# A change to a kernel

A Trainium2 kernel in raw Bass. Each change is traced through the code before it is run; then its result is given, and at the end why.

## The inputs

From the reference program:

~~~python
kernel_name = 'mk_adaln_attn_ffn_d1_seqx_r4_0b67e6'
~~~

The reference program's inputs, by name, type and shape:

~~~text
x: float32 [32, 64, 512]
itok_B_0_7: int32 [32]
fside_8xS_0: float32 [8, 64]
itok_B_0_6: int32 [32]
L0_cond_weights: float32 [8, 64, 64]
L0_attn_in_proj_w: float32 [2048, 512]
L0_attn_conv1d_w: float32 [1024, 4]
L0_attn_x_proj_w: float32 [160, 1024]
L0_attn_dt_proj_w: float32 [1024, 128]
L0_attn_dt_proj_bias: float32 [1024]
L0_attn_A_log: float32 [1024, 16]
L0_attn_D_param: float32 [1024]
L0_attn_out_proj_w: float32 [512, 1024]
L0_cond2_W: float32 [512, 512]
L0_cond2_A: float32 [8, 16, 512]
L0_cond2_Bm: float32 [8, 512, 16]
L0_cond2_scalings: float32 [8]
L0_ffn_gate_w: float32 [16, 512]
L0_ffn_expert_up_w: float32 [16, 704, 512]
L0_ffn_expert_down_w: float32 [16, 512, 352]
L0_ffn_shared_up_w: float32 [1408, 512]
L0_ffn_shared_down_w: float32 [512, 704]
~~~

## The kernel

This version passes the check below. Parts that the changes do not touch are left out, as marked.

~~~python
from contextlib import ExitStack
import numpy as np
import concourse.bass as bass
from concourse import mybir
from concourse.alu_op_type import AluOpType as ALU
F32, I32 = mybir.dt.float32, mybir.dt.int32
ACT = mybir.ActivationFunctionType
AX = mybir.AxisListType
P = 128
LOG_EXP = "natural_log_exp_and_others"
BATCH, SEQ, DM = 32, 64, 512
TOK = BATCH * SEQ
DIN, NST, RANK, TAPS, SUBJ = 1024, 16, 128, 4, 8
BLK = 512
NBLK = TOK // BLK
BB = BLK // SEQ
TB = BLK // P
KM = DM // P
DT = DIN // P
HALVES = 2
HT = DT // HALVES
STEPS = HALVES * NST
SCANS = STEPS * HT
SUMS = STEPS * TB
RING = 2
BESIDE = [
    [["turn1", "cond0"], ["out0", "dt4"], ["out1"], ["ln4", "out2", "cond1"],
# ... lines 28 to 30 left out
    [["turn0", "x7"], ["z2", "silu1"], ["w0", "z3"], ["rank0", "zsilu0"],
# ... lines 32 to 35 left out
LINE = [pieces for half in BESIDE for pieces in half]
ROWS = BATCH + 2 * BB
CONDS = BB // RING
AHEAD = [f"cond{c}" for c in range(CONDS)] + [f"x{e}" for e in range(DT)] + [
    "silu0", "silu1", "rank0", "rank1", "dt0", "ln0", "bc0", "bc1", "dt1", "ln1", "ct", "dt2", "ln2", "dt3", "ln3"]
AFTER = ["turn1"] + [f"out{i}" for i in range(2 * KM)] + ["xa"] + [
# ... lines 42 to 51 left out
BANKS = 2
BODY = [piece for pieces in LINE for piece in pieces]
def runs(j, piece):
    name, i = name_and_number(piece)
    if j == 0 and (piece == "turn1" or name in OF_LAST_BLOCK):
# ... lines 57 to 60 left out
class Use:
    def __init__(self, uses, by_act):
        self.by_act = by_act
        self.bank = len(uses) % BANKS
        self.last = uses[-BANKS] if len(uses) >= BANKS else None
        uses.append(self)
    def filled(self, full, emptied):
        self.number = full
        self.place = emptied
SECTIONS = [("ahead", 0, AHEAD)]
SECTIONS += [("body", j, [piece for piece in BODY if runs(j, piece)]) for j in range(NBLK)]
SECTIONS += [("after", NBLK, AFTER)]
def uses_by_piece():
    uses, of = [], {}
    full, emptied = 0, {True: 0, False: 0}
    for section, j, pieces in SECTIONS:
        for piece in pieces:
# ... lines 78 to 83 left out
            else:
                of[section, j, piece] = [Use(uses, by_act) for _ in range(HT if name == "turn" else 1)]
# ... lines 86 to 95 left out
class Place:
    def __init__(self, section, j, piece):
        ahead = section == "ahead"
        self.block = 0 if ahead else j + 1 if piece in NEXT else j
        self.uses = USES_OF.get((section, j, piece), [])
        if self.uses:
            use = self.uses[0]
            self.bank = use.bank
            self.full = use.number
            if use.by_act:
# ... lines 106 to 118 stand in the diff
        section, of, piece = STREAM[n - SLOTS]
        if section == "body":
            at = of * STEPS + step_of(piece) + 2
            if at == j * STEPS + m:
                due.append(n)
    return due
ARENA = (("u", DT * BLK), ("delta", DT * BLK), ("h", RING * HT * BLK), ("dbx", HT * BLK), ("xc", DT * BLK),
         ("zs", DT * BLK), ("sp", 2 * RING * BLK))
ARENA_WIDTH = sum(width for _, width in ARENA)
def arena_at(name):
    return sum(width for _, width in ARENA[:[known for known, _ in ARENA].index(name)])
def mamba(nc, ctx, arena, ident, logits, parts, x_pad, itok, cond_w, cond_b, rows_d, in_wT, xp_wT, dt_wT, out_wT, chan, ident_d,
          mix_d, bt_d, x1_d, x2_d, x2T_d):
    NCH = NST + TAPS + 2
    A0, W0, DTB, DSK = 0, NST, NST + TAPS, NST + TAPS + 1
    def sb(name, shape, dt=F32):
        return ctx.enter_context(nc.sbuf_tensor(name, shape, dt))
    def ps(name, shape):
        return ctx.enter_context(nc.psum_tensor(name, shape, F32))
    def sem(name):
        return ctx.enter_context(nc.semaphore(name))
    def in_arena(name, width=None):
        at = arena_at(name)
        return arena[:, at:at + (width or dict(ARENA)[name])]
    wt = sb("wt", [P, SLOTS, KM, P])
    w_xp = sb("w_xp", [P, DT, RANK + 2 * NST])
    w_dt = sb("w_dt", [RANK, DIN])
    b_T = sb("b_T", [NADAPT * LRANK, DM])
# ... lines 147 to 150 left out
    a_neg = sb("a_neg", [P, DT, NST])
# ... lines 152 to 154 left out
    hid = sb("hid", [P, RING, KM, BLK])
    xpad = sb("xpad", [P, RING, BB, SEQ + TAPS - 1])
    skip = sb("skip", [P, DT, BLK])
    rank = sb("rank", [RANK, BLK])
    c_next = sb("c_next", [P, TB, NST])
    c_now = sb("c_now", [P, TB, NST])
    b_all = sb("b_all", [P, RING, BLK])
# ... lines 162 to 172 stand in the diff
    delta = in_arena("delta").rearrange("p (d t) -> p d t", d=DT)
    h = in_arena("h").rearrange("p (s d t) -> p s d t", s=RING, d=HT)
    dbx = in_arena("dbx").rearrange("p (d t) -> p d t", d=HT)
    xc = in_arena("xc").rearrange("p (d t) -> p d t", d=DT)
    zs = in_arena("zs").rearrange("p (d t) -> p d t", d=DT)
    sp_e, sp_w = [in_arena("sp")[:, i * RING * BLK:(i + 1) * RING * BLK].rearrange("p (s t) -> p s t", s=RING)
                  for i in range(2)]
    da = [ps(f"da{i}", [P, BLK]) for i in range(RING)]
    hT = [ps(f"hT{t}", [P, HT * P]) for t in range(TB)]
    banks = [ps(f"bank{i}", [P, BLK]) for i in range(BANKS)]
    const_in = sem("const_in")
    mix_in = sem("mix_in")
    wt_full = [sem(f"wt_full{s}") for s in range(SLOTS)]
# ... lines 186 to 193 left out
    x2_stored = [sem(f"x2_stored{s}") for s in range(RING)]
# ... lines 195 to 207 left out
    bank_full = sem("bank_full")
# ... lines 209 to 217 left out
    delta_step = sem("delta_step")
    u_ready = sem("u_ready")
    da_full = sem("da_full")
    dbx_made = sem("dbx_made")
# ... lines 222 to 230 stand in the diff
    row_w = u[0:ROWS].rearrange("p d t -> p (d t)")[:, 0:SEQ * SEQ]
    x_blk = x_pad.rearrange("(k b) c f -> k b c f", b=BB)
    x_rows = x_pad.rearrange("b c f -> (b c) f").rearrange("(k t p) f -> k t p f", t=TB, p=P)
    x1_rows = x1_d.rearrange("(k t p) f -> k t p f", t=TB, p=P)
    x2_rows = x2_d[0:TOK].rearrange("(k t p) f -> k t p f", t=TB, p=P)
    with nc.Block() as block:
        @block.sync
        def _(sp):
            def load_b(j, m):
# ... lines 240 to 242 left out
                row = bt_d[bass.ds(j, 1), m % NST, :]
                sp.dma_start(b_all[:, m % RING, :], row.broadcast_to([P, BLK])).then_inc(b_full[m % RING], 16)
            def load_tile(n):
                section, j, piece = STREAM[n]
                name, i = name_and_number(piece)
                if n >= SLOTS:
                    sp.wait_ge(bank_full, Place(*STREAM[n - SLOTS]).full + 1)
                if name == "x":
                    tile = in_wT[:, :, i * P:(i + 1) * P]
                elif name == "z":
                    tile = in_wT[:, :, DIN + i * P:DIN + (i + 1) * P]
                elif name == "out":
                    tile = out_wT[:, i % 2 * HT:i % 2 * HT + HT, i // 2 * P:(i // 2 + 1) * P]
                elif name == "xa":
# ... lines 257 to 259 left out
                sp.dma_start(wt[:, n % SLOTS], tile).then_inc(wt_full[n % SLOTS], 16)
# ... lines 261 to 266 left out
            def store_x1(section, j, t):
                sp.wait_ge(act_emptied, Place(section, j, f"xr{t}").act + 1)
                sp.dma_start(x1_rows[j, t], res[:, t, :]).then_inc(x1_stored, 16)
            def store_x2T(section, j):
                sp.wait_ge(act_emptied, Place(section, j, f"w{KM - 1}").act + 1)
                sp.dma_start(x2T_d[j - 1], x2T[:]).then_inc(x2T_stored, 16)
            def store_x2(section, j, t):
                sp.wait_ge(act_emptied, Place(section, j, f"row{t}").act + 1)
                sp.dma_start(x2_rows[j - 1, t], x2_sb[:, t % RING, :]).then_inc(x2_stored[t % RING], 16)
# ... lines 276 to 281 left out
            for n in range(SLOTS):
# ... lines 283 to 287 left out
            sp.dma_start(b_T[:], mix_d["b_T"]).then_inc(mix_in, 16)
# ... lines 289 to 291 left out
            for n in range(SLOTS, SLOTS + DT):
                load_tile(n)
            for j in range(NBLK):
                for m in range(STEPS):
# ... lines 296 to 300 left out
                    for t in range(TB if j else 0):
                        if m == step_of(f"xr{t}") + 2:
                            store_x1("body", j, t)
                    if j and m == step_of(f"w{KM - 1}") + 2:
                        store_x2T("body", j)
                    for t in range(TB if j else 0):
                        if m == step_of(f"row{t}") + 2:
                            store_x2("body", j, t)
# ... lines 309 to 312 left out
            for n in range(SLOTS, len(STREAM)):
                if STREAM[n - SLOTS][0] == "after":
# ... lines 315 to 322 left out
            for s in range(RING):
                sp.wait_ge(x2_stored[s], 16 * TB // RING * NBLK)
        @block.tensor
        def _(pe):
            def take(at, i=0):
                use = at.uses[i]
                if use.last is not None:
                    pe.wait_ge(act_emptied if use.last.by_act else dve_emptied, use.last.place + 1)
                return banks[use.bank]
            def cond(at, c):
# ... lines 333 to 338 left out
                mm.then_inc(bank_full, 1)
            def tile_of(section, j, piece):
                n = TILE_OF[section, j, piece]
                pe.wait_ge(wt_full[n % SLOTS], 16 * (n // SLOTS + 1))
                return wt[:, n % SLOTS]
            def in_proj(section, j, at, piece):
                bank = take(at)
                if piece == "x0":
                    pe.wait_ge(act_emptied, Place(section, j, f"cond{CONDS - 1}").act + 1)
# ... lines 348 to 351 left out
                mm.then_inc(bank_full, 1)
            def rank_proj(at, part):
                bank = banks[at.bank]
                pe.wait_ge(xc_ready, at.block * HALVES + part + 1)
# ... lines 356 to 359 left out
                if part == 1:
                    mm.then_inc(bank_full, 1)
            def bc_proj(at, part):
                bank = banks[at.bank]
                if part == 0:
                    take(at)
                for d in range(part * HT, part * HT + HT):
                    mm = nc.tensor.matmul(bank[0:2 * NST, :], w_xp[:, d, RANK:], xc[:, d, :],
                                          start=(d == 0), stop=(d == DT - 1))
                if part == 1:
                    mm.then_inc(bank_full, 1)
            def turn_bc(section, j, at):
                bank = take(at)
                pe.wait_ge(act_emptied, Place(section, j, "bc0").act + 1)
                for t in range(TB):
                    mm = nc.tensor.matmul(bank[:, t * 2 * NST:(t + 1) * 2 * NST], bc[:, t * P:(t + 1) * P],
                                          ident[0:2 * NST, 0:2 * NST], start=True, stop=True)
                mm.then_inc(bank_full, 1)
            def dt_proj(section, j, at, d):
                bank = take(at)
                if d == 0:
                    pe.wait_ge(act_emptied, Place(section, j, "rank0").act + 1)
# ... lines 382 to 388 stand in the diff
                        mm = nc.tensor.transpose(bank[:, t * P:(t + 1) * P], yacc[:, t, d * P:(d + 1) * P], ident[:])
                    mm.then_inc(bank_full, 1)
            def out_proj(section, j, at, i):
                f, part = divmod(i, 2)
                bank = banks[at.bank]
# ... lines 394 to 401 left out
                if part == 1:
# ... lines 403 to 406 left out
                    mm.then_inc(bank_full, 1)
            def x1_row(section, j, at, t):
                bank = take(at)
                pe.wait_ge(act_emptied, Place(section, j, f"out{2 * KM - 1}").act + 1)
                for k in range(KM):
                    mm = nc.tensor.transpose(bank[:, k * P:(k + 1) * P], x1T[:, k, t * P:(t + 1) * P], ident[:])
                mm.then_inc(bank_full, 1)
            def adapters(section, j, at):
                bank = take(at)
                pe.wait_ge(act_emptied, Place(section, j, f"out{2 * KM - 1}").act + 1)
# ... lines 417 to 419 left out
                mm.then_inc(bank_full, 1)
            def mixed(section, j, at, e):
                bank = take(at)
                w = tile_of(section, j, f"w{e}")
# ... lines 424 to 430 stand in the diff
                for k in range(KM):
                    mm = nc.tensor.transpose(bank[:, k * P:(k + 1) * P], x2T[:, k, t * P:(t + 1) * P], ident[:])
                mm.then_inc(bank_full, 1)
            def gate_logits(section, j, at):
                bank = take(at)
                pe.wait_ge(act_emptied, Place(section, j, f"w{KM - 1}").act + 1)
# ... lines 437 to 440 left out
                mm.then_inc(bank_full, 1)
            def piece_of(section, j, piece):
                at = Place(section, j, piece)
# ... lines 444 to 446 left out
                elif name in ("x", "z"):
                    in_proj(section, j, at, piece)
                elif name == "rank":
                    rank_proj(at, i)
                elif name == "bc":
                    bc_proj(at, i)
                elif name == "ct":
                    turn_bc(section, j, at)
                elif name == "dt":
                    dt_proj(section, j, at, i)
                elif name == "turn":
                    turn(at, i)
                elif name == "out":
                    out_proj(section, j, at, i)
                elif name == "xr":
                    x1_row(section, j, at, i)
                elif name == "xa":
                    adapters(section, j, at)
                elif name == "w":
                    mixed(section, j, at, i)
                elif name == "row":
                    x2_row(section, j, at, i)
                elif name == "lg":
# ... lines 470 to 477 stand in the diff
                    mm.then_inc(hT_full, 1)
            pe.wait_ge(const_in, 32)
            pe.wait_ge(ones_set, 1)
            for piece in AHEAD:
# ... lines 482 to 485 left out
            for j in range(NBLK):
                for m in range(STEPS):
                    mine = [piece for piece in at_step(j, m) if name_and_number(piece)[0] in EMPTIED]
                    for piece in mine[:1]:
                        piece_of("body", j, piece)
                    turn_h(j, m, range(0, TB // 2))
                    for piece in mine[1:]:
                        piece_of("body", j, piece)
# ... lines 494 to 497 left out
        def _(act):
            def load_x(block, c):
                x_rows = x_blk[bass.ds(block + 1, 1), c * RING:(c + 1) * RING].rearrange("o s c f -> c (o s) f")
                act.dma_start(x_in[0:SEQ, :, :], x_rows).then_inc(x_full, 16)
                w_rows = rows_d[bass.ds(block * BB + c * RING, RING)].rearrange("s (c l) -> c s l", l=SEQ)
                act.dma_start(w_sel[:], w_rows).then_inc(x_full, 16)
            def cond(at, c):
                act.wait_ge(bank_full, at.full + 1)
                rows = slice(c * RING * SEQ, (c + 1) * RING * SEQ)
                nc.scalar.copy(hid[:, at.block % RING, :, rows].rearrange("p k (s l) -> p s k l", s=RING),
                               banks[at.bank][:].rearrange("p (s k l) -> p s k l", s=RING, k=KM)).then_inc(act_emptied, 1)
                if c + 1 < CONDS:
                    load_x(at.block, c + 1)
                elif at.block + 1 < NBLK:
                    load_x(at.block + 1, 0)
            def conv_in(section, at, e):
                act.wait_ge(bank_full, at.full + 1)
# ... lines 515 to 521 left out
                rows = banks[at.bank][:].rearrange("p (b l) -> p b l", b=BB)
                nc.scalar.copy(xpad[:, e % RING, :, TAPS - 1:], rows)
                nc.scalar.mul(xc[:, e, :], banks[at.bank][:], ch[:, e, W0 + TAPS - 1:W0 + TAPS]).then_inc(act_emptied, 1)
            def silu_x(at, half):
                mine = slice(half * HT, half * HT + HT)
                act.wait_ge(conv_step, (at.block * DT + half * HT + HT) * (TAPS - 1))
                nc.scalar.activation(xc[:, mine, :], xc[:, mine, :], ACT.Silu).then_inc(xc_ready, 1)
                nc.scalar.preload_act_table_set(LOG_EXP)
            def silu_z(j, half):
                mine = slice(half * HT, half * HT + HT)
                act.wait_ge(act_emptied, Place("body", j, f"z{half * HT + HT - 1}").act + 1)
                nc.scalar.activation(zs[:, mine, :], zs[:, mine, :], ACT.Silu).then_inc(zs_ready, 1)
                nc.scalar.preload_act_table_set(LOG_EXP)
            def skips(j, at, i):
                for e in (2 * i, 2 * i + 1):
                    if i == 0:
                        if j:
                            act.wait_ge(bank_full, Place("body", j, "out7").full + 1)
                        act.wait_ge(xc_ready, (at.block + 1) * HALVES)
                    nc.scalar.mul(skip[:, e, :], xc[:, e, :], ch[:, e, DSK:DSK + 1]).then_inc(skip_ready, 1)
            def rank_out(at):
                act.wait_ge(bank_full, at.full + 1)
                nc.scalar.copy(rank[:], banks[at.bank][:]).then_inc(act_emptied, 1)
            def bc_out(at):
                act.wait_ge(bank_full, at.full + 1)
                act.wait_ge(x1_stored, max(at.block - 1, 0) * 16 * TB)
                nc.scalar.copy(bc, banks[at.bank][0:2 * NST, :]).then_inc(act_emptied, 1)
                act.wait_ge(act_emptied, at.act + 1)
                act.dma_start(bt_d[bass.ds(at.block, 1)].rearrange("o n t -> (o n) t"), bc[0:NST, :]).then_inc(bt_stored, 16)
            def softplus(section, at, d):
                bias = ch[:, d, DTB:DTB + 1]
                s = d % RING
                act.wait_ge(bank_full, at.full + 1)
                if section == "body" or d >= RING:
                    act.wait_ge(corr_ready, at.block * DT + d - RING + 1)
                if section == "body":
                    act.wait_ge(da_full, at.block * SCANS - (SCANS // HALVES if d < HT else 0) + 1)
                nc.scalar.activation(sp_e[:, s, :], banks[at.bank][:], ACT.Abs, bias=bias).then_inc(sp_step, 1)
                nc.scalar.activation(delta[:, d, :], banks[at.bank][:], ACT.Relu, bias=bias).then_inc(act_emptied, 1)
                act.wait_ge(sp_step, at.block * (2 * DT) + 2 * d + 1)
                nc.scalar.activation(sp_e[:, s, :], sp_e[:, s, :], ACT.Exp, scale=-1.0).then_inc(sp_step, 1)
            def log1p(section, at, d):
                s = d % RING
                act.wait_ge(sp_step, at.block * (2 * DT) + 2 * d + 2)
                if section == "body" or d >= RING:
                    act.wait_ge(delta_step, at.block * (2 * DT) + 2 * (d - RING) + 1)
                if section == "body":
                    act.wait_ge(dbx_made, at.block * SCANS + DBX0 - (SCANS // HALVES if d < HT else 0))
                nc.scalar.activation(sp_w[:, s, :], sp_e[:, s, :], ACT.Identity, bias=1.0)
                nc.scalar.activation(u[:, d, :], sp_e[:, s, :], ACT.Ln, bias=1.0).then_inc(sp_ready, 1)
            def z_out(at, e):
                act.wait_ge(bank_full, at.full + 1)
# ... lines 574 to 578 left out
                nc.scalar.copy(zs[:, e, :], banks[at.bank][:]).then_inc(act_emptied, 1)
            def x1_out(at, f):
                act.wait_ge(bank_full, at.full + 1)
                nc.scalar.copy(x1T[:, f, :], banks[at.bank][:]).then_inc(act_emptied, 1)
            def x1_row_out(at, t):
                act.wait_ge(bank_full, at.full + 1)
                nc.scalar.copy(res[:, t, :], banks[at.bank][:]).then_inc(act_emptied, 1)
            def mixed_out(at, e):
                act.wait_ge(bank_full, at.full + 1)
                act.wait_ge(x2T_stored, 16 * (at.block - 1))
                nc.scalar.copy(x2T[:, e, :], banks[at.bank][:]).then_inc(act_emptied, 1)
            def x2_row_out(at, t):
                act.wait_ge(bank_full, at.full + 1)
                act.wait_ge(x2_stored[t % RING], 16 * (TB // RING * (at.block - 1) + t // RING))
                nc.scalar.copy(x2_sb[:, t % RING, :], banks[at.bank][:]).then_inc(act_emptied, 1)
            def logits_out(at):
                act.wait_ge(bank_full, at.full + 1)
                nc.scalar.copy(logits[:, at.block - 1].rearrange("p t e -> p (t e)"), banks[at.bank][:, 0:TB * EXP]) \
                    .then_inc(act_emptied, 1)
            def piece_of(section, j, piece):
                at = Place(section, j, piece)
# ... lines 600 to 602 left out
                elif name == "x":
                    conv_in(section, at, i)
                elif name == "silu":
                    silu_x(at, i)
                elif name == "zsilu":
                    silu_z(j, i)
                elif name == "skip":
                    skips(j, at, i)
                elif name == "rank" and i == 1:
                    rank_out(at)
                elif name == "bc" and i == 1:
                    bc_out(at)
                elif name == "dt":
                    softplus(section, at, i)
                elif name == "ln":
                    log1p(section, at, i)
                elif name == "z":
                    z_out(at, i)
                elif name == "out" and i % 2:
                    x1_out(at, i // 2)
                elif name == "xr":
                    x1_row_out(at, i)
                elif name == "w":
                    mixed_out(at, i)
                elif name == "row":
                    x2_row_out(at, i)
                elif name == "lg":
                    logits_out(at)
            def decay(j, g, n, i):
                m = g * NST + n
                d = g * HT + i
                if n == 0:
                    act.wait_ge(delta_step, j * (2 * DT) + 2 * d + 2)
                act.wait_ge(scan_done, j * SCANS + HT * m + i + 1 + SCAN0 - RING)
                rows = delta[:, d, :].rearrange("p (b l) -> p b l", b=BB)
# ... lines 638 to 643 stand in the diff
            nc.scalar.activation(a_neg[:], ch[:, :, A0:A0 + NST], ACT.Exp).then_inc(a_step, 1)
            act.wait_ge(a_step, 1)
            nc.scalar.mul(a_neg[:], a_neg[:], -1.0).then_inc(a_step, 1)
            act.wait_ge(rows_stored, 32)
            load_x(0, 0)
            act.wait_ge(set_up, N_SET)
            act.wait_ge(a_step, 2)
            for piece in AHEAD:
                piece_of("ahead", 0, piece)
            for j in range(NBLK):
# ... lines 654 to 659 stand in the diff
                                piece_of("body", j, piece)
            for piece in AFTER:
                if name_and_number(piece)[0] not in EMPTIED_BY_DVE:
                    piece_of("after", NBLK, piece)
            act.wait_ge(act_emptied, Place("after", NBLK, "lg").act + 1)
# ... lines 665 to 667 left out
        def _(dve):
            def conv(at, e):
                dve.wait_ge(act_emptied, at.act + 1)
                out = xc[:, e, :].rearrange("p (b l) -> p b l", b=BB)
                for k in range(TAPS - 1):
                    if k:
                        dve.wait_ge(conv_step, at.block * ((TAPS - 1) * DT) + (TAPS - 1) * e + k)
                    nc.vector.scalar_tensor_tensor(out=out, in0=xpad[:, e % RING, :, k:k + SEQ],
                                                   scalar=ch[:, e, W0 + k:W0 + k + 1], in1=out,
                                                   op0=ALU.mult, op1=ALU.add).then_inc(conv_step, 1)
            def correct(at, d):
                s = d % RING
                dve.wait_ge(sp_ready, at.block * DT + d + 1)
                nc.vector.scalar_tensor_tensor(out=sp_w[:, s, :], in0=sp_w[:, s, :], scalar=-1.0, in1=sp_e[:, s, :],
                                               op0=ALU.add, op1=ALU.subtract, reverse1=True).then_inc(corr_ready, 1)
            def c_out(section, at):
                dve.wait_ge(bank_full, at.full + 1)
                if section == "body":
                    dve.wait_ge(c_copied, at.block)
                both = banks[at.bank][:, 0:TB * 2 * NST].rearrange("p (t n) -> p t n", t=TB)
                nc.vector.tensor_copy(c_next[:], both[:, :, NST:]).then_inc(dve_emptied, 1)
            def make_u(at, d):
                dve.wait_ge(delta_step, at.block * (2 * DT) + 2 * d + 2)
                dve.wait_ge(xc_ready, at.block * HALVES + d // HT + 1)
                nc.vector.tensor_tensor(u[:, d, :], delta[:, d, :], xc[:, d, :], ALU.mult).then_inc(u_ready, 1)
            def add_skip(at, half, i):
                d = half * HT + i
                dve.wait_ge(skip_ready, at.block * DT + (0 if half else d + 1) + SKIP0)
                dve.wait_ge(bank_full, at.full + i + 1)
                nc.vector.tensor_tensor(skip[:, d, :], banks[at.uses[i].bank][:], skip[:, d, :], ALU.add).then_inc(dve_emptied, 1)
                if half:
                    dve.wait_ge(zs_ready, at.block * HALVES)
                    dve.wait_ge(dve_emptied, at.dve + i + 1)
                    nc.vector.tensor_tensor(skip[:, d, :], skip[:, d, :], zs[:, d, :], ALU.mult).then_inc(y_ready[1], 1)
# ... lines 702 to 709 stand in the diff
                dve.wait_ge(mix_in, 16 * MIX_CONSTS)
                nc.vector.tensor_copy(ids_f, ids_i).then_inc(mask_step, 1)
                dve.wait_ge(mask_step, 1)
                nc.vector.tensor_scalar(mask[:], ids_f, row_scale[:, 0:1], row_scale[:, 1:2], ALU.is_equal, ALU.mult) \
# ... lines 714 to 723 left out
            def piece_of(section, j, piece):
                at = Place(section, j, piece)
# ... lines 726 to 728 left out
                elif name == "ln":
                    correct(at, i)
                elif name == "ct":
                    c_out(section, at)
                elif name == "xa":
                    masked(at)
            def scan(j, g, n, i):
                m = g * NST + n
                at = j * SCANS + HT * m + i
                dve.wait_ge(da_full, at + 1)
                dve.wait_ge(dbx_made, at + DBX0 + 1)
# ... lines 740 to 757 stand in the diff
            nc.vector.memset(x_in[SEQ:SEQ + 1, :, :], 1.0).then_inc(ones_set, 1)
            dve.wait_ge(set_up, N_SET)
            for piece in AHEAD:
                piece_of("ahead", 0, piece)
                if piece.startswith("ln"):
                    make_u(Place("ahead", 0, piece), name_and_number(piece)[1])
# ... lines 764 to 770 stand in the diff
                    for i in range(HT):
                        scan(j, g, n, i)
                        if n == 0:
                            turned = f"turn{1 - g}"
                            if not runs(j, turned):
                                continue
                            if i == RING - 1:
                                add_skip(Place("body", j, turned), 1 - g, 0)
                            if i >= RING:
                                add_skip(Place("body", j, turned), 1 - g, i - 1)
                        elif i % RING == RING - 1:
                            for t in range(i - RING + 1, i + 1):
                                add_state(j, g, n - 1, t)
                    if n == 0 and runs(j, turned):
                        add_skip(Place("body", j, turned), 1 - g, HT - 1)
                    for piece in at_step(j, m):
                        if name_and_number(piece)[0] in ("ct", "xa"):
                            piece_of("body", j, piece)
                    if m:
                        for piece in at_step(j, m - 1):
                            if name_and_number(piece)[0] in ("x", "ln"):
                                piece_of("body", j, piece)
                    if m >= 2:
                        for piece in at_step(j, m - 2):
                            if piece.startswith("ln"):
                                make_u(Place("body", j, piece), name_and_number(piece)[1])
                    if n == NST - 1:
                        for t in range(TB):
                            add_state(j, g, n, t)
                for piece in at_step(j, STEPS - 2):
                    if piece.startswith("ln"):
                        make_u(Place("body", j, piece), name_and_number(piece)[1])
            for i in range(HT):
                add_skip(Place("after", NBLK, "turn1"), 1, i)
# ... lines 805 to 808 left out
        def _(pool):
            def finish_delta(at, d):
                pool.wait_ge(corr_ready, at.block * DT + d + 1)
                nc.gpsimd.tensor_tensor(u[:, d, :], u[:, d, :], sp_w[:, d % RING, :], ALU.add).then_inc(delta_step, 1)
                pool.wait_ge(delta_step, at.block * (2 * DT) + 2 * d + 1)
                nc.gpsimd.tensor_tensor(delta[:, d, :], delta[:, d, :], u[:, d, :], ALU.add).then_inc(delta_step, 1)
            def gate(j, d):
                at = Place("body", j, "turn0")
                pool.wait_ge(zs_ready, at.block * HALVES + 1)
                pool.wait_ge(dve_emptied, at.dve + d + 1)
                nc.gpsimd.tensor_tensor(skip[:, d, :], skip[:, d, :], zs[:, d, :], ALU.mult).then_inc(y_ready[0], 1)
            def piece_of(section, j, piece):
                name, i = name_and_number(piece)
                if name == "ln":
                    finish_delta(Place(section, j, piece), i)
                elif name == "gate":
                    gate(j, i)
            def inflow(j, g, n, i):
                m = g * NST + n
                d = g * HT + i
                if n == 0:
                    pool.wait_ge(u_ready, j * DT + d + 1)
                if i == 0:
                    pool.wait_ge(b_full[m % RING], j * (16 * STEPS // RING) + 16 * (m // RING + 1))
# ... lines 833 to 838 stand in the diff
                                             in_offset=bass.IndirectOffsetOnAxis(ap=itok_sb[:, 0:1], axis=0)) \
                    .then_inc(row_w_full, 16)
            pool.sem_inc(dbx_made, DBX0)
            pool.sem_inc(y_ready[0], Y0)
            pool.wait_ge(set_up, N_SET)
            for piece in AHEAD:
                piece_of("ahead", 0, piece)
            for j in range(NBLK):
# ... lines 847 to 852 stand in the diff
                            due = due + [piece for later in range(m - behind + 1, STEPS) for piece in at_step(j, later)]
                        for piece in due:
                            if piece.startswith(name):
                                piece_of("body", j, piece)
            raw = [hid[:, s].rearrange("p k t -> p (k t)")[:, 0:2 * SPAD] for s in range(RING)]
            def load_raw(i):
                nc.gpsimd.dma_start(raw[i % RING], parts["raw"][i]).then_inc(ahead_full[i % RING], 16)
            pool.wait_ge(bank_full, Place("body", NBLK - 1, f"z{DT - 1}").full + 1)
            load_raw(0)
            pool.wait_ge(hT_full, NBLK * SUMS)
# ... lines 863 to 875 left out
NADAPT, LRANK = 8, 16
EXP, GROUPS, TOP_GROUPS, TOP = 16, 4, 2, 4
# ... lines 878 to 883 left out
TILES = TOK // P
# ... lines 885 to 901 left out
def product(nc, out, lhs, rhs, first, last):
# ... lines 903 to 905 left out
    return nc.tensor.matmul(out, lhs_lo, rhs_hi, start=False, stop=last)
# ... lines 907 to 911 left out
def rank(nc, dve, keep):
# ... lines 913 to 927 left out
    yield follows(nc.vector.tensor_reduce(total[:], sc[:], AX.X, ALU.add))
# ... lines 929 to 933 left out
    own = g_top[:].unsqueeze(3).broadcast_to([P, TILES, GROUPS, GROUPS])
    dve.wait_ge(keep["tri_in"], 32)
    yield follows(nc.vector.tensor_tensor(g_more[:], other, own, ALU.is_gt))
    yield follows(nc.vector.tensor_tensor(g_tie[:], other, own, ALU.is_equal))
    yield follows(nc.vector.tensor_tensor(g_tie[:], g_tie[:], tri_g[:].unsqueeze(1).broadcast_to([P, TILES, GROUPS, GROUPS]), ALU.mult))
    yield follows(nc.vector.tensor_tensor(g_more[:], g_more[:], g_tie[:], ALU.add))
    yield follows(nc.vector.tensor_reduce(g_rank[:], g_more[:], AX.X, ALU.add))
    yield follows(nc.vector.tensor_scalar(g_rank[:], g_rank[:], float(TOP_GROUPS), None, ALU.is_lt))
    yield follows(nc.vector.tensor_tensor(by_group, by_group, g_rank[:].unsqueeze(3).broadcast_to([P, TILES, GROUPS, PER_GROUP]), ALU.mult))
    for j in range(NBLK):
        mine = sc[:, j * TB:(j + 1) * TB, :]
        other = mine.unsqueeze(2).broadcast_to([P, TB, EXP, EXP])
        own = mine.unsqueeze(3).broadcast_to([P, TB, EXP, EXP])
        yield follows(nc.vector.tensor_tensor(e_more[:], other, own, ALU.is_gt))
        yield follows(nc.vector.tensor_tensor(e_tie[:], other, own, ALU.is_equal))
# ... lines 949 to 965 left out
def shared(nc, keep, x1_d, x2_d, x2T_d, d, up_d, dn_d, out_d):
    ctx = ExitStack()
    def sb(name, shape, dt=F32):
        return ctx.enter_context(nc.sbuf_tensor(name, shape, dt))
    def ps(name, shape):
        return ctx.enter_context(nc.psum_tensor(name, shape, F32))
    def sem(name):
        return ctx.enter_context(nc.semaphore(name))
# ... lines 974 to 993 left out
    before = sb("before", [P, EXP, TILES])
# ... lines 995 to 1053 left out
    with ctx, nc.Block() as block:
# ... lines 1055 to 1146 left out
        def _(dve):
# ... lines 1148 to 1152 left out
            def expert(j, last=False):
# ... lines 1154 to 1173 left out
                for t in range(TB):
# ... lines 1175 to 1177 left out
                    nc.vector.tensor_tensor(res[:, t, :], yp[t % RING][:], res[:, t, :], ALU.add).then_inc(y_out, 1)
# ... lines 1179 to 1233 left out
            def list_out():
                dve.wait_ge(picks_summed, CHUNKS)
                lists = keep["lists"]
                nc.vector.tensor_scalar(lists[:, :, 0], list_ps[:, 0:LIST_TILES], pad_row_f[:, 0:1], None, ALU.add).then_inc(listed, 1)
# ... lines 1238 to 1275 left out
        def _(pool):
# ... lines 1277 to 1280 left out
            for s in range(RING):
                pool.sem_inc(gathers, 1)
# ... lines 1283 to 1286 left out
def experts(nc, keep, up_d, dn_d, x2_d, out_d):
    ctx = ExitStack()
    def sb(name, shape, dt=F32):
        return ctx.enter_context(nc.sbuf_tensor(name, shape, dt))
    def ps(name, shape):
        return ctx.enter_context(nc.psum_tensor(name, shape, F32))
    def sem(name):
        return ctx.enter_context(nc.semaphore(name))
# ... lines 1295 to 1320 left out
    added = sem("added")
# ... lines 1322 to 1361 left out
    with ctx, nc.Block() as block:
        @block.sync
        def _(sp):
# ... lines 1365 to 1380 left out
            for r in range(RING):
                sp.sem_inc(slots_full[r], 16)
            for r in range(RING, TILES_AHEAD):
                load_slots(r, r)
            sp.sem_inc(w_full[0], 32)
            for r in range(1, WSEMS):
                load_weights(r, r)
            def tile(j, r):
                i = j * TURN + r
                sp.wait_ge(added, 16 * (i + 2))
# ... lines 1391 to 1393 left out
            def last_steps(count):
                sp.wait_ge(added, 16 * (count + LAG + 1))
# ... lines 1396 to 1402 left out
        def _(pe):
# ... lines 1404 to 1442 left out
            pe.sem_inc(y_full, 1)
# ... lines 1444 to 1462 left out
        def _(act):
# ... lines 1464 to 1480 left out
            act.sem_inc(y_out, Y0)
            act.sem_inc(silu_done, 1)
# ... lines 1483 to 1490 left out
            def tile(j, r):
# ... lines 1492 to 1499 left out
                act.wait_ge(added, 16 * (i + 1))
                nc.scalar.mul(y[:, r % YS, :], yp[r % RING][:], slots[:, r, 1:2].bitcast(F32)).then_inc(y_out, 1)
            run_tiles(act, tile)
        @block.vector
        def _(dve):
# ... lines 1505 to 1534 left out
            dve.sem_inc(a_done, 1)
            dve.sem_inc(aT_out, 1)
            dve.sem_inc(gate_ready, 1)
            dve.sem_inc(up_ready, 1)
            dve.sem_inc(dn_ready, 1)
# ... lines 1540 to 1569 left out
        def _(pool):
            def gather(s, r, loaded, turned):
# ... lines 1572 to 1574 left out
                pool.sem_inc(gathers, 1)
# ... lines 1576 to 1578 left out
            def add_rows(r):
                nc.gpsimd.indirect_dma_start(out=out_d, out_offset=bass.IndirectOffsetOnAxis(ap=slots[:, r % LISTS, 0:1], axis=0),
                                             in_=y[:, r % YS, :], in_offset=None, compute_op=ALU.add).then_inc(added, 16)
            def add(i, r):
                pool.wait_ge(y_out, i + Y0 - LAG + 1)
                pool.wait_ge(added, i * 16 + 16)
                pool.sem_inc(scatters, 1)
# ... lines 1586 to 1704 left out
~~~

## The check

Each version is built for the chip and then run in the instruction-level simulator with its race detector on. The run must end, and the outputs must be finite and agree with the reference within bounds. A version can fail by a data race, a semaphore race, a deadlock, NaN or inf, wrong values, a read of memory that it has not written, or a refusal by the build. The simulator fills memory that was never written with NaN and refuses most reads of bytes that still belong to an earlier tile. The race detector takes semaphore waits and drains, with what follows from them, as order. Queue order serves between TensorE's matmuls and transposes, except in the row-tile case below; on another engine it does not order a compute instruction's write after an earlier compute instruction's read, whatever the distance. It also counts as data races, when nothing orders them, two engines on one PSUM bank and 32-partition quadrant, reads included; two matmuls from different row tiles of one tiling mode into one bank and quadrant; and two Pool instructions in which different Q7 cores both read or both write the same 16 partitions, the cores being counted from each operand's start partition. A wait on an engine's compute instruction covers its earlier compute instructions. Most reads of SBUF or PSUM bytes last written under another tensor's name are refused, padding included.

## Change 1, to the kernel above

~~~diff
--- before.py
+++ after.py
@@ -106,13 +106,24 @@
                 self.act = use.place
             else:
                 self.dve = use.place
+SHIFTED = (2, 3)
+SHIFTED_STATES = NST - 2
+def shifted(m, t):
+    return t in SHIFTED and m % NST < SHIFTED_STATES
+def sums_by_dve(j, m, t):
+    own = [(k, tile) for k in range(STEPS) for tile in range(TB) if not shifted(k, tile)]
+    return j * len(own) + sum(at <= (m, t) for at in own)
+def scaled_by_act(j, m):
+    return j * HALVES * SHIFTED_STATES + m // NST * SHIFTED_STATES + min(m % NST + 1, SHIFTED_STATES)
+def added_states(j, m):
+    return scaled_by_act(j, m) - (j * HALVES + m // NST + 1)
 def turned_bc(block):
     return Place("ahead", 0, "ct") if block == 0 else Place("body", block - 1, "ct")
 STREAMED = {"x", "z", "out", "xa", "w"}
 STREAM = [(section, j, piece) for section, j, pieces in SECTIONS for piece in pieces
           if name_and_number(piece)[0] in STREAMED]
 TILE_OF = {use: n for n, use in enumerate(STREAM)}
-SLOTS = 6
+SLOTS = 5
 def tiles_due(j, m):
     due = []
     for n in range(SLOTS, len(STREAM)):
@@ -162,11 +173,12 @@
     yacc = sb("yacc", [P, TB, HT * P])
     res = sb("res", [P, TB, DM])
     x1T = sb("x1T", [P, KM, BLK])
-    xam = sb("xam", [NADAPT * LRANK, BLK])
     x2T = sb("x2T", [P, KM, BLK])
     x2_sb = sb("x2_sb", [P, RING, DM])
     bc = res[0:2 * NST, 0, :]
     row_b = x1T[0:ROWS, 0, 0:SEQ]
+    xam = x2_sb[:, 1, :]
+    stage = sb("stage", [P, len(SHIFTED), HT * P])
     ids_i = x2_sb[:, 0, 0:BATCH].bitcast(I32)
     ids_f = x2_sb[:, 0, BATCH:2 * BATCH]
     u = in_arena("u").rearrange("p (d t) -> p d t", d=DT)
@@ -222,9 +234,12 @@
     scan_done = sem("scan_done")
     hT_full = sem("hT_full")
     sum_done = sem("sum_done")
+    scaled = {t: sem(f"scaled{t}") for t in SHIFTED}
+    added = {t: sem(f"state_added{t}") for t in SHIFTED}
     c_copied = sem("c_copied")
     y_ready = [sem(f"y_ready{half}") for half in range(HALVES)]
-    DBX0, SCAN0, SUM0 = RING * HT, HT, TB
+    DBX0, SCAN0 = RING * HT, HT
+    ADDED = 16
     SKIP0, Y0 = 1, HT
     MIX_CONSTS = 4
     N_SET = 3
@@ -382,7 +397,7 @@
                 nc.tensor.matmul(bank[:], w_dt[:, d * P:(d + 1) * P], rank[:], start=True, stop=True) \
                     .then_inc(bank_full, 1)
             def turn(at, half):
-                pe.wait_ge(sum_done, at.block * SUMS + SUM0 + (0 if half else SUMS // HALVES))
+                pe.wait_ge(sum_done, sums_by_dve(at.block - 1, STEPS - 1, TB - 1) if half else sums_by_dve(at.block, NST - 1, TB - 1))
                 for d in range(HT):
                     bank = take(at, d)
                     for t in range(TB):
@@ -424,7 +439,7 @@
                 for k in range(KM):
                     nc.tensor.matmul(bank[:], w[:, k, :], x1T[:, k, :], start=(k == 0), stop=False)
                 pe.wait_ge(dve_emptied, Place(section, j, "xa").dve + 1)
-                nc.tensor.matmul(bank[:], b_T[:, e * P:(e + 1) * P], xam[:], start=False, stop=True).then_inc(bank_full, 1)
+                nc.tensor.matmul(bank[:], b_T[:, e * P:(e + 1) * P], xam, start=False, stop=True).then_inc(bank_full, 1)
             def x2_row(section, j, at, t):
                 bank = take(at)
                 pe.wait_ge(act_emptied, Place(section, j, f"w{KM - 1}").act + 1)
@@ -470,8 +485,12 @@
                     gate_logits(section, j, at)
             def turn_h(j, m, tiles):
                 pe.wait_ge(scan_done, j * SCANS + SCAN0 + HT * (m + 1))
+                last = (j, m - 1) if m else (j - 1, STEPS - 1)
                 for t in tiles:
-                    pe.wait_ge(sum_done, j * SUMS + TB * m + t + 1)
+                    if last[0] >= 0 and shifted(last[1], t):
+                        pe.wait_ge(scaled[t], scaled_by_act(*last))
+                    elif last[0] >= 0:
+                        pe.wait_ge(sum_done, sums_by_dve(*last, t))
                     for d in range(HT):
                         mm = nc.tensor.transpose(hT[t][:, d * P:(d + 1) * P], h[:, m % RING, d, t * P:(t + 1) * P],
                                                  ident[:])
@@ -638,6 +657,18 @@
                 out = da[i % RING][:].rearrange("p (b l) -> p b l", b=BB)
                 nc.scalar.activation(out[:, :, 1:], rows[:, :, 1:], ACT.Exp, scale=a_neg[:, d, n:n + 1]) \
                     .then_inc(da_full, 1)
+            def scale_state(j, m, t):
+                n = m % NST
+                act.wait_ge(hT_full, j * SUMS + TB * m + t + 1)
+                if n == 0:
+                    act.wait_ge(c_copied, j + 1)
+                    if m or j:
+                        act.wait_ge(bank_full, Place("body", j, "turn0" if m else "turn1").uses[-1].number + 1)
+                    out = yacc[:, t, :]
+                else:
+                    act.wait_ge(added[t], ADDED * (added_states(j, m) - 1))
+                    out = stage[:, SHIFTED.index(t), :]
+                nc.scalar.mul(out, hT[t][:], c_now[:, t, n:n + 1]).then_inc(scaled[t], 1)
             act.sem_inc(skip_ready, SKIP0)
             nc.scalar.preload_act_table_set(LOG_EXP)
             act.wait_ge(const_in, 32)
@@ -654,6 +685,9 @@
                 for m in range(STEPS):
                     for i in range(HT):
                         decay(j, *divmod(m, NST), i)
+                        for t in SHIFTED:
+                            if m >= 2 and shifted(m - 2, t) and i == t - SHIFTED[0] + 1:
+                                scale_state(j, m - 2, t)
                         if m and i % RING == RING - 1:
                             mine = [piece for piece in at_step(j, m - 1) if name_and_number(piece)[0] not in EMPTIED_BY_DVE | {"gate"}]
                             for piece in (mine[:1] if i == RING - 1 else mine[1:]):
@@ -702,8 +736,9 @@
             def masked(at):
                 b = at.block - 1
                 dve.wait_ge(mask_step, 2)
+                dve.wait_ge(x2_stored[1], 16 * TB // RING * b)
                 dve.wait_ge(bank_full, at.full + 1)
-                nc.vector.tensor_tensor(xam[:].rearrange("p (b l) -> p b l", b=BB), banks[at.bank][:].rearrange("p (b l) -> p b l", b=BB),
+                nc.vector.tensor_tensor(xam.rearrange("p (b l) -> p b l", b=BB), banks[at.bank][:].rearrange("p (b l) -> p b l", b=BB),
                                         mask[:, b * BB:(b + 1) * BB].unsqueeze(2).broadcast_to([P, BB, SEQ]),
                                         ALU.mult).then_inc(dve_emptied, 1)
             def make_mask():
@@ -740,18 +775,22 @@
                 nc.vector.tensor_tensor_scan(h[:, n % RING, i, :], da[i % RING][:], dbx[:, i, :], 0.0,
                                              ALU.mult, ALU.add).then_inc(scan_done, 1)
             def add_state(j, g, n, t):
-                at = j * SUMS + TB * (g * NST + n) + t
+                m = g * NST + n
+                if shifted(m, t):
+                    return
                 scalar = c_now[:, t, n:n + 1]
-                dve.wait_ge(hT_full, at + 1)
+                dve.wait_ge(hT_full, j * SUMS + TB * m + t + 1)
                 if n == 0:
                     dve.wait_ge(c_copied, j + 1)
                     nc.vector.tensor_scalar(yacc[:, t, :], hT[t][:], scalar, None, ALU.mult).then_inc(sum_done, 1)
                 else:
-                    dve.wait_ge(sum_done, at + SUM0 - TB + 1)
+                    if shifted(m - 1, t):
+                        dve.wait_ge(added[t], ADDED * added_states(j, m - 1))
+                    else:
+                        dve.wait_ge(sum_done, sums_by_dve(j, m - 1, t))
                     nc.vector.scalar_tensor_tensor(out=yacc[:, t, :], in0=hT[t][:], scalar=scalar, in1=yacc[:, t, :],
                                                    op0=ALU.mult, op1=ALU.add).then_inc(sum_done, 1)
             dve.sem_inc(scan_done, SCAN0)
-            dve.sem_inc(sum_done, SUM0)
             for s in range(RING):
                 nc.vector.memset(da[s][:].rearrange("p (b l) -> p b l", b=BB)[:, :, 0:1], 0.0).then_inc(set_up, 1)
             nc.vector.memset(xpad[:, :, :, 0:TAPS - 1], 0.0).then_inc(set_up, 1)
@@ -764,7 +803,10 @@
             make_mask()
             for j in range(NBLK):
                 dve.wait_ge(dve_emptied, turned_bc(j).dve + 1)
-                dve.wait_ge(sum_done, j * SUMS + SUM0)
+                if j:
+                    dve.wait_ge(sum_done, sums_by_dve(j - 1, STEPS - 1, TB - 1))
+                    for t in SHIFTED:
+                        dve.wait_ge(scaled[t], scaled_by_act(j - 1, STEPS - 1))
                 nc.vector.tensor_copy(c_now[:], c_next[:]).then_inc(c_copied, 1)
                 for m in range(STEPS):
                     g, n = divmod(m, NST)
@@ -833,6 +875,10 @@
                 pool.wait_ge(scan_done, j * SCANS + HT * m + i + 1)
                 nc.gpsimd.tensor_tensor(dbx[:, i, :], u[:, d, :], b_all[:, m % RING, :], ALU.mult) \
                     .then_inc(dbx_made, 1)
+            def add_shifted(j, m, t):
+                pool.wait_ge(scaled[t], scaled_by_act(j, m))
+                nc.gpsimd.dma_start(out=yacc[:, t, :], in_=stage[:, SHIFTED.index(t), :], accum_op=ALU.add) \
+                    .then_inc(added[t], ADDED)
             pool.wait_ge(itok_in, 16)
             for table, rows in ((cond_w, row_w), (cond_b, row_b)):
                 nc.gpsimd.indirect_dma_start(out=rows, out_offset=None, in_=table,
@@ -847,6 +893,9 @@
                 for m in range(STEPS):
                     for i in range(HT):
                         inflow(j, *divmod(m, NST), i)
+                    for t in SHIFTED:
+                        if m >= 2 and (m - 2) % NST and shifted(m - 2, t):
+                            add_shifted(j, m - 2, t)
                     for behind, name in ((1, "gate"), (2, "ln")):
                         due = at_step(j, m - behind) if m >= behind else []
                         if m == STEPS - 1:
~~~

### Trace

1. The hunks in order.
   - Helpers: tiles 2 and 3, states 0..13, get `shifted`, `sums_by_dve`, `scaled_by_act`, `added_states`. `SLOTS` goes from 6 to 5.
   - Buffers: `xam` becomes `x2_sb[:, 1, :]`; `stage` [128, 2, 512] is new.
   - Semaphores `scaled[t]`, `added[t]` are new and `SUM0` goes.
   - PE: `turn`, `mixed` and `turn_h` get new waits or operands.
   - ACT: `scale_state` is new, issued at step m for m-2.
   - DVE: `masked`, `add_state` and the `c_now` copy change waits.
   - Pool: `add_shifted` is an accumulating DMA from `stage` into `yacc`.

2. Space per partition. `wt` loses one slot, 4·128·4 = 2048 bytes. `xam` loses 512·4 = 2048. `stage` adds 2·512·4 = 4096. The net is 0 bytes. PSUM is untouched: 2 `da`, 4 `hT`, 2 `banks`.

3. Counts. A block has 32·4 = 128 sums, of which 2·28 = 56 are shifted, so `len(own)` = 72. DVE emits sums in (m, t) order, so `sum_done` follows `sums_by_dve`. `scaled_by_act(0, m)` gives 1 at m=0, 14 at m=13, 14 still at 14 and 15, 15 at 16, 28 at 29 and 31. `added_states` gives 0, 13, 13 at m=0, 13, 16, and 14 at 17. ACT issues m-2 for m = 2..31, hence 0..13 and 16..29: 28 per tile, as counted. Pool skips n=0: 26 per tile, as counted.

4. Can PE overwrite `hT[t]` while ACT still reads it? `turn_h(j, m, t)` with last = m-1 shifted waits `scaled[t] >= scaled_by_act(last)`; at m=14 that is 14, the read of state 13. At m=15, 16 and at m=0 of the next block, last is states 14 or 15, and `sum_done` is waited. For j=0, m=0 nothing preceded, so no wait is needed and the removed `SUM0` pre-increment is not missed. ACT and DVE never read one `hT[t]` fill together, so no bank conflict arises.

5. `stage` reuse. For m=2, ACT waits `added >= 16·(2-1)` = 16, the end of the DMA of state 1. For m=1 it waits 0, and no earlier reader exists. For m=17 it waits 16·13, all DMAs of the first half. That closes it.

6. Do two accumulating DMAs overlap on `yacc[:, t]`? The Trainium skill's page "DMA: Bandwidth & Descriptors" says an accumulate reads its destination and writes it later, and that one must wait for the earlier DMA's semaphore. The Pool waits `scaled[t]` for m; ACT produced that only after `added[t]` reached the full count for every earlier DMA. So one DMA per tile is in flight, on its own semaphore per tile, and no partial count can be met by another. The fp32 accumulate is issued from GpSimd, the queue that page requires, between SBUF operands of equal dtype.

7. First write of `yacc[:, t]`. State 0 is written by ACT. At m=0 of j>0 it waits `bank_full` for the last use of `turn1`, and at m=16 for `turn0`, so PE's reads are over. PE's `turn` waited `sum_done` through (15, 3), or the whole block for half 1, so DVE's last write is before it too. The DMA of state 1 waits `scaled >= 2`, which covers ACT's earlier write. j=0, m=0 has no predecessor among printed lines.

8. DVE takes over at state 14. m=14: `shifted(13, t)` is true, wait `added[t] >= 16·13` in block 0, the full chain. State 15 waits `sum_done` of (14, t). For `t` 0 and 1 the wait is `sum_done` of m-1. `turn0` waits `sums_by_dve(j, 15, 3)`, and tile 3 state 15 is DVE's.

9. `c_now`. ACT reads it after `c_copied >= j+1` at n=0; later reads follow on the queue after that wait. DVE rewrites it after `scaled[t] >= scaled_by_act(j-1, 31)` = 28j for both tiles. That orders the moved reads.

10. Can the new waits form a cycle? Step 15: ACT issues decay 0 and 1, scale (13, 2), a piece of step 14, decay 2, scale (13, 3), decay 3. Decay 2 needs scan (15, 0), which DVE issues first. Scale (13, 3) needs PE's turn of (13, 3), which needs scaled (12, 3) from ACT's step 14. Pool issues inflow 15 (needing scans of step 14), then the DMAs of 13. DVE reaches state 14 of tiles 2 and 3 only after scan (15, 3), whose decay ACT reaches without it. PE's turn (14, 2) needs scaled (13, 2), already passed. No cycle is formed.

11. Does Pool's `finish_delta`, now behind the DMA wait, block ACT? Pool at step m handles `ln` of step m-2 after waiting for scale (m-2, 3) of ACT's step m. ACT at step m runs `log1p` of step m-1, needing `delta_step` of the `ln` two earlier. A cycle would need `ln` d-2 and d in adjacent steps. The printed part of `BESIDE` shows no such pair; the other entries are left out. DVE's `make_u` at step m depends on ACT scale (m-2, 3), and that needs only scan (m, 0), earlier on DVE.

12. `xam` on `x2_sb` slot 1. `masked` for b waits `x2_stored[1] >= 32·b`: b=0 gives 0, b=3 gives 96, the two stores per block of slot 1 for all earlier blocks. Later, `x2_row_out` of `row1` waits `bank_full` of `row1`, after all `mixed` matmuls on PE's in-order queue, which themselves waited for the DVE write. Each slot keeps one tensor name. `ids_i` and `ids_f` lie in slot 0. Shape [128, 512] matches the `b_T` contraction of 128.

13. `SLOTS` = 5. Initial loads are 0..4, then 5..12 release the eight ahead `x` tiles, then body loads come at step S(n-5)+2. `wt_full` counts use the same constant. A stall would need six streamed tiles within two adjacent steps; 29 per 32 steps, at most two in any printed step, do not show that. The final-block case at steps 30 and 31 depends on the same test for either depth.

14. `scale_state` operands: PSUM read, SBUF write, [128,1] scale, legal on ScalarE. Bank order in `turn` reads is unaffected.

15. Nothing followed to a failure. The riskiest new access is the accumulating DMA into `yacc[:, t]`; it is ordered by `act.wait_ge(added[t], ADDED * (added_states(j, m) - 1))` with `pool.wait_ge(scaled[t], ...)`, and by DVE's wait on `added[t]`. The residue is unseen piece spacing, which could only produce a deadlock. The forecast is that the version passes.

Verdict before the run: it passes the check (chance of passing: 80 in 100).

### Result

The version failed with a data race.

~~~text
RaceCondition: Single-core race (core 0)
WRITE(arena_kept) without proper synchronization with prior op READ(arena_kept) which is PE instruction #105, but this WRITE is only synchronized with PE instructions through #104.
Prior Instruction I-810 :  PE Matmult wait:S[scan_done]>=8 out=[dt.float32@hT2_set:[[512, 128], [1, 128]]] in=[dt.float32@ident_kept_set:[[128, 128], [1, 128]], dt.float32@arena_kept_set+8448:[[24576, 128], [1, 128]]] start_tensor_calc=True stop_tensor_calc=True is_transpose=True tile_size=(128, 128) tile_position=(0, 0) 
Current Instruction I-7934 : DVE TensorScalarPtr wait:S[dbx_made]>=17 out=[dt.float32@arena_kept_set+8192:[[24576, 128], [1, 512]]] in=[dt.float32@da0_set:[[512, 128], [1, 512]], 0, dt.float32@arena_kept_set+12288:[[24576, 128], [1, 512]]] op0=AluOpType.mult reverse0=False op1=AluOpType.add reverse1=False apply_transpose=False is_tensor_scalar_addr=False is_scalar_tensor_tensor=True is_tensor_tensor_scan=True negate_second_output=False  update:S[scan_done]++1
~~~

## Trying a fix

No step of the trace asks who keeps a scan off `h` while PE still reads it. The arena puts `h` at 8192, so the PE transpose at +8448, after `scan_done` >= 8, reads state 0, d=0, tile 2. The DVE scan waits `dbx_made` >= 17, that is 8 + 8 + 1: m=2, i=0, writing slot 0 at 8192. DVE has waited `hT_full` only for tiles 0 and 1 of state 0, PE's #104. Before the change `add_state` waited for all four tiles during step 1. The new `return` skips that wait for tiles 2 and 3 in every shifted state, so slot 1 has the same fault. DVE must again wait before the slot is rewritten. Waiting ahead of the `return` restores the former place and counts for all states, while ACT and Pool keep the moved sums.

~~~diff
--- before.py
+++ after.py
@@ -777,8 +777,8 @@
             def add_state(j, g, n, t):
                 m = g * NST + n
+                dve.wait_ge(hT_full, j * SUMS + TB * m + t + 1)
                 if shifted(m, t):
                     return
                 scalar = c_now[:, t, n:n + 1]
-                dve.wait_ge(hT_full, j * SUMS + TB * m + t + 1)
                 if n == 0:
                     dve.wait_ge(c_copied, j + 1)
~~~

Before scan (m, 0) DVE now has waited for all four turns of state m-2, so both slots of `h` are safe, the block boundary included. Counts and space stay. The new risk is a cycle: turn (m, 3) needs scale (m-1, 3), but ACT issues that before decay (m+1, 3), which DVE's scan already needed ahead of this wait. Left-out piece spacing and a second race behind the first one remain possible; a pass is likelier. Chance of passing: 77 in 100.

The patched version passed the check.

The pass confirms that moving the `hT_full` wait ahead of the `return` cures the race, and that the feared cycle does not occur in this check; the patched version was not run on a chip. Tiles 2 and 3 are waited for at i=3 of the next step, before DVE's remaining pieces of that step, while only the scan after them needs it. The moved sums stay on ACT and Pool. No other printed place needs mending.

## Why change 1 failed

The check's rule decides: an engine's write needs semaphore order after another engine's read, and DVE's wait count reached only tile 1. Before the change the waits inside `add_state` were that order. `da_full` cannot replace them, since ACT issues `decay` i=0 and i=1 of step 2 ahead of `scale_state(j, 0, 2)`. A chip is exposed too: the Trainium skill's architecture overview calls unsynced concurrent access to the same memory a real hazard.

The trace in hindsight. No step visited the reuse of `h[:, m % RING, ...]` by DVE's scan. Step 4 asked only "Can PE overwrite `hT[t]` while ACT still reads it?", the destination of the transposes, and never who releases their source. Step 1 recorded that `add_state` changes its waits, but the early return was not treated as removing `dve.wait_ge(hT_full, ...)` for tiles 2 and 3. Step 15 then called the `yacc` DMA the riskiest access. Its sentences "Nothing followed to a failure" and that the residue "could only produce a deadlock" were false: the remaining fault was a data race, and the printed lines were enough to find it.

The printed code showed the gap: `scan` itself waits only `da_full` and `dbx_made` before it writes `h[:, n % RING, i, :]`. In step 2, scan i=1 was open in the same way as i=0. Scan i=2 was not: after scan i=1, DVE's `add_state` for state 1, tile 0, waits `hT_full` >= 5, which covers all four turns of state 0.

Step 10 used these same positions, but only to look for a cycle.

To carry over. When work moves off an engine, list the waits that go with it and check every later write of that engine which relied on them, including reuse of the ring slot that feeds the moved work's producer.
